# A change to a kernel

A Trainium2 kernel in raw Bass. Each change is traced through the code before it is run; then its result is given, and at the end why.

## The inputs

The reference program's inputs, by name, type and shape:

~~~text
x: float32 [32, 128, 128]
ctx_1024: float32 [32, 128, 128]
mask_BxS2_fk1: float32 [32, 128]
L0_xattn_Wq: float32 [128, 128]
L0_xattn_bq: float32 [128]
L0_xattn_Wk: float32 [128, 128]
L0_xattn_bk: float32 [128]
L0_xattn_Wv: float32 [128, 128]
L0_xattn_bv: float32 [128]
L0_xattn_Wo: float32 [128, 128]
L0_xattn_bo: float32 [128]
L0_ffn_gate_w: float32 [32, 128]
L0_ffn_w1: float32 [32, 128, 96]
L0_ffn_w3: float32 [32, 128, 96]
L0_ffn_w2: float32 [32, 96, 128]
L0_ffn_e_bias: float32 [32]
L1_xattn_Wq: float32 [128, 1024]
L1_xattn_Wk: float32 [128, 1024]
L1_xattn_Wv: float32 [128, 1024]
L1_xattn_Wo: float32 [1024, 128]
L1_ffn_gate_w: float32 [128, 8]
L1_ffn_w1: float32 [8, 128, 64]
L1_ffn_w3: float32 [8, 128, 64]
L1_ffn_w2: float32 [8, 64, 128]
L1_ffn_ws1: float32 [128, 128]
L1_ffn_ws3: float32 [128, 128]
L1_ffn_ws2: float32 [128, 128]
~~~

## The kernel

This version passes the check below. Parts that the changes do not touch are left out, as marked.

~~~python
import concourse.bass as bass
from concourse import mybir
from contextlib import ExitStack
import math
import numpy as np
F32 = mybir.dt.float32
F32R = mybir.dt.float32r
F16 = mybir.dt.float16
ACT = mybir.ActivationFunctionType
ALU = mybir.AluOpType
AX = mybir.AxisListType
B, S, D = 32, 128, 128
P = 128
H = 16
D0, D1 = D // H, 64
GB = 4
G = B // GB
# ... lines 18 to 54 left out
def attention(nc, mem, layer, bank, x_all, ctx_all, const, weights):
    c = Attn(layer)
    RW, HD = c.rows, c.hd
    NF = len(c.fills)
    T4 = GB * P
    def sb(name, shape, dt=F32):
        return mem.enter_context(nc.sbuf_tensor(f"{name}_l{layer}", shape, dt))
    def sem(name):
        return mem.enter_context(nc.semaphore(f"{name}_l{layer}"))
# ... lines 64 to 75 left out
    else:
        q_pad = sb("q_pad", [P, 2, c.nchunk, 4, T4], F16)
# ... lines 78 to 85 left out
    v_hi = sb("v_hi", [P, 2, GB, H, HD + 1], F16)
    v_lo = sb("v_lo", [P, 2, GB, H, HD + 1], F16)
    negmax = sb("negmax", [P, 2, P])
    negmax_t = sb("negmax_t", [P, 2, P], F16)
# ... lines 90 to 97 left out
    s_stats, s_mv, s_var, s_rstd, s_xhat, s_ctx = (sem(n) for n in ("stats", "mv", "var", "rstd", "xhat", "ctx"))
    s_fill, s_upper, s_lower = sem("fill"), sem("upper"), sem("lower")
    s_max_mm, s_max = sem("max_mm"), sem("max")
    s_nmt_mm, s_nmt = sem("nmt_mm"), sem("nmt")
    s_scores, s_exp, s_exp_hi, s_exp_lo = sem("scores"), sem("exp"), sem("exp_hi"), sem("exp_lo")
    s_pv, s_den, s_rden, s_att = sem("pv"), sem("den"), sem("rden"), sem("att")
    s_att_mm, s_att_t, s_out_mm, s_x = sem("att_mm"), sem("att_t"), sem("out_mm"), sem("x")
    s_set, s_vcol, s_qrow = sem("set"), sem("vcol"), sem("qrow")
    s_apart = sem("apart")
# ... lines 107 to 118 left out
    with nc.Block() as block:
        @block.tensor
        def _(pe):
            def fill(g, parity, i):
# ... lines 123 to 143 left out
                elif layer:
                    w_hi, w_lo = weights["wv"]
                    j, half = divmod(n, 2)
                    cols, tok = slice(half * 512, (half + 1) * 512), slice(j * P, (j + 1) * P)
# ... lines 148 to 150 left out
                else:
                    w_hi, w_lo = weights["wv"]
                    for j in range(GB):
                        oj, tok = o[:, j * D:(j + 1) * D], slice(j * P, (j + 1) * P)
# ... lines 155 to 159 left out
            def maxima(u, g, parity, t, wait):
# ... lines 161 to 165 left out
                tok = slice(j * P, (j + 1) * P)
                for i, (ch, row, _) in enumerate(c.unit(r)):
                    rows = slice(row, row + RW)
# ... lines 169 to 172 left out
            def transpose_maxima(b, j, wait):
# ... lines 174 to 176 left out
                nc.tensor.transpose(bank[TR_BANK][:, 0:P], negmax[:, j % 2, :], ident[:]).then_inc(s_nmt_mm, 1)
            def scores(u, b, parity, s, wait):
                j, r = divmod(s, NU)
                if r == 0:
                    pe.wait_ge(s_nmt, b + 1)
                if wait:
                    pe.wait_ge(s_exp_hi, u - 1)
                tok = slice(j * P, (j + 1) * P)
# ... lines 185 to 187 left out
                for i, (ch, row, _) in enumerate(c.unit(r)):
                    rows = slice(row, row + RW)
                    o = bank[T_BANK[r % 2]][:, i * P:(i + 1) * P]
                    if layer:
# ... lines 192 to 194 left out
                        nc.tensor.matmul(o, k_b[rows, parity, ch, tok], qa, start=False, stop=False)
                    sel = const["sel"][rows, (4 * r + i if layer == 0 else ch), :]
                    last_ = nc.tensor.matmul(o, sel, negmax_t[rows, j % 2, :], start=False, stop=layer == 1 or i == 3)
                last_.then_inc(s_scores, 1)
            def values(u, g, parity, s, wait):
                j, r = divmod(s, NU)
# ... lines 201 to 207 left out
                for i, (_, _, h) in enumerate(c.unit(r)):
                    o = bank[PV_BANK][:, i * (HD + 1):(i + 1) * (HD + 1)]
                    q = slice(i * P, (i + 1) * P)
                    nc.tensor.matmul(o, p_hi[:, r, q], v_hi[:, parity, j, h, :], start=True, stop=False)
                    nc.tensor.matmul(o, p_hi[:, r, q], v_lo[:, parity, j, h, :], start=False, stop=False)
                    last_ = nc.tensor.matmul(o, p_lo[:, r, q], v_hi[:, parity, j, h, :], start=False, stop=True)
                last_.then_inc(s_pv, 1)
# ... lines 215 to 222 left out
            def out(b):
                pe.wait_ge(s_att_t, b * c.natt + c.natt)
                n = H * HD // P
# ... lines 226 to 241 left out
            def body(g, parity, first, last):
                for s in range(US):
                    j, r = divmod(s, NU)
# ... lines 245 to 266 left out
            def tail():
                for n in range(LAG, 0, -1):
                    values(B * NU - n, G - 1, 1, US - n, wait=True)
# ... lines 270 to 274 left out
        def _(act):
            def fill(g, parity, i):
# ... lines 277 to 279 left out
                if kind in "xc":
                    nc.scalar.activation((x_hi if kind == "x" else c_hi)[:, :], o[:, :],
                                         ACT.Copy).then_inc(s_upper, 1)
                elif kind in "qk" and layer == 0:
                    m = "qk".index(kind)
                    nc.scalar.activation(rounded_qk[:, m, :], o[:, :], ACT.Identity,
                                         scale=const["low"][:, m:m + 1],
                                         bias=weights["low_bias"][:, 4 * m + n:4 * m + n + 1]).then_inc(s_upper, 1)
                elif kind in "qk":
                    nc.scalar.activation((q_a if kind == "q" else k_a)[:, parity, n, :], o[:, :],
                                         ACT.Copy).then_inc(s_upper, 1)
                elif layer:
                    j, half = divmod(n, 2)
                    nh = H // 2
                    nc.scalar.activation(v_hi[:, parity, j, half * nh:(half + 1) * nh, 0:HD],
                                         o[:, :].rearrange("p (h d) -> p h d", d=HD), ACT.Copy,
                                         scale=mask_g[:, parity, j:j + 1]).then_inc(s_upper, 1)
                else:
                    nc.scalar.activation(v_hi[:, parity, :, :, 0:HD].rearrange("p j h d -> p (j h) d"),
                                         o[:, :].rearrange("p (h d) -> p h d", d=HD), ACT.Copy).then_inc(s_upper, 1)
            def transposed_maxima(b, j):
                act.wait_ge(s_nmt_mm, b + 1)
                nc.scalar.activation(negmax_t[:, j % 2, :], bank[TR_BANK][:, 0:P], ACT.Copy).then_inc(s_nmt, 1)
            def exponentials(u, r, wait):
                act.wait_ge(s_scores, u + 1)
                if wait:
                    act.wait_ge(s_pv, u - NU + 1)
                nc.scalar.activation(probs[:, r, :], bank[T_BANK[r % 2]][:, :], ACT.Exp,
                                     scale=c.scale, bias=lift[:, :]).then_inc(s_exp, 1)
                nc.scalar.activation(p_hi[:, r, :], bank[T_BANK[r % 2]][:, :], ACT.Exp,
                                     scale=c.scale, bias=lift[:, :]).then_inc(s_exp_hi, 1)
            def transposed_att(b, n):
                act.wait_ge(s_att_mm, b * c.natt + n + 1)
                width = 512 if layer else P
                nc.scalar.activation(att_t[:, n * 512:n * 512 + width], bank[TR_BANK][:, 0:width],
                                     ACT.Copy).then_inc(s_att_t, 1)
# ... lines 316 to 322 left out
            def body(g, parity, first, last):
                for s in range(US):
                    j, r = divmod(s, NU)
# ... lines 326 to 345 left out
        def _(dve):
            def statistics(g):
                for j in range(GB):
                    last_ = nc.vector.bn_stats(stats[:, j, :], x_all[:, bass.ds((g * GB + j) * D, D)])
                last_.then_inc(s_stats, 1)
                dve.wait_ge(s_stats, g + 1)
                dve.sem_inc(s_apart, 1)
                for j in range(GB):
                    last_ = nc.vector.bn_aggr(meanvar[:, j, :], stats[:, j, :])
                last_.then_inc(s_mv, 1)
            def normalise(g):
                dve.wait_ge(s_rstd, g + 1)
                for j in range(GB):
                    last_ = nc.vector.tensor_scalar(xhat[:, j, :], x_all[:, bass.ds((g * GB + j) * D, D)],
                                                    meanvar[:, j, 0:1], rstd[:, j:j + 1],
                                                    ALU.subtract, ALU.mult)
                last_.then_inc(s_xhat, 1)
            def fill(g, parity, i):
# ... lines 364 to 366 left out
                if kind in "xc":
                    hi, lo = (x_hi, x_lo) if kind == "x" else (c_hi, c_lo)
                    last_ = nc.vector.tensor_tensor(lo[:, :], o[:, :], hi[:, :].bitcast(F32), ALU.subtract)
                elif kind in "qk" and layer == 0:
                    m = "qk".index(kind)
                    last_ = nc.vector.scalar_tensor_tensor(
                        q_row[:, :] if kind == "q" else k_a[:, parity, n, :], o[:, :],
                        weights["bias"][:, 4 * m + n:4 * m + n + 1], rounded_qk[:, m, :], ALU.add, ALU.subtract)
                    if kind == "q":
                        last_.then_inc(s_qrow, 1)
                        dve.wait_ge(s_qrow, g * c.nchunk + n + 1)
                        for part in range(4):
                            last_ = nc.vector.tensor_scalar(q_pad[:, parity, n, part, :], q_row[:, :],
                                                            const["quarter"][:, part:part + 1], None, ALU.mult)
                elif kind in "qk":
                    hi, lo = (q_a, q_b) if kind == "q" else (k_a, k_b)
                    last_ = nc.vector.tensor_tensor(lo[:, parity, n, :], o[:, :], hi[:, parity, n, :], ALU.subtract)
                elif layer:
                    j, half = divmod(n, 2)
                    heads = slice(half * (H // 2), (half + 1) * (H // 2))
                    last_ = nc.vector.scalar_tensor_tensor(
                        v_lo[:, parity, j, heads, 0:HD], o[:, :].rearrange("p (h d) -> p h d", d=HD),
                        mask_g[:, parity, j:j + 1], v_hi[:, parity, j, heads, 0:HD], ALU.mult, ALU.subtract)
                else:
                    last_ = nc.vector.tensor_tensor(
                        v_lo[:, parity, :, :, 0:HD].rearrange("p j h d -> p (j h) d"),
                        o[:, :].rearrange("p (h d) -> p h d", d=HD),
                        v_hi[:, parity, :, :, 0:HD].rearrange("p j h d -> p (j h) d"), ALU.subtract)
                last_.then_inc(s_lower, 1)
            def maxima(u, t):
                j, r = divmod(t, NU)
                dve.wait_ge(s_max_mm, u + 1)
                m0 = 4 * r if layer == 0 else c.unit(r)[0][1] + c.unit(r)[0][0]
                nc.vector.tensor_reduce(negmax[:, j % 2, m0:m0 + 4],
                                        bank[M_BANK[t % 2]][:, :].rearrange("p (a b) -> p a b", b=P),
                                        AX.X, ALU.max, negate=True).then_inc(s_max, 1)
            def attention_out(u, j, r):
                dve.wait_ge(s_pv, u + 1)
# ... lines 405 to 410 left out
                if layer == 0:
                    dst = att[:, j % 2, h0 * HD:(h0 + 4) * HD].rearrange("p (h d) -> p h d", d=HD)
                else:
                    dst = att[:, j % 2, :].rearrange("p (c n d) -> p c n d", n=c.npart, d=HD)
                    dst = dst[:, h0 // c.npart:h0 // c.npart + 4, h0 % c.npart, :]
                nc.vector.tensor_tensor(dst, o[:, :, 0:HD],
                                        rden[:, r % 2, :].unsqueeze(2).broadcast_to([P, 4, HD]),
# ... lines 418 to 422 left out
            def prologue():
                nc.vector.memset(negmax[:, :, :], 0.0)
                nc.vector.memset(v_lo[:, :, :, :, HD], 0.0)
                if layer == 0:
                    nc.vector.memset(v_hi[:, :, :, :, HD], 1.0)
                nc.vector.memset(lift[:, :], LN_LIFT).then_inc(s_set, 1)
                dve.wait_ge(s_set, 1)
                statistics(0)
# ... lines 431 to 435 left out
            def body(g, parity, first, last):
                for s in range(US):
                    j, r = divmod(s, NU)
                    b, u = g * GB + j, g * US + s
                    prev = not (first and j == 0)
                    if s == 0 and not last:
                        statistics(g + 1)
# ... lines 443 to 460 left out
        def _(pool):
            def deviation(g):
                pool.wait_ge(s_mv, g + 1)
                nc.gpsimd.tensor_tensor(vareps[:, :], meanvar[:, :, 1], const["eps"][:, :].broadcast_to([P, GB]),
                                        ALU.add).then_inc(s_var, 1)
                pool.wait_ge(s_var, (2 if layer else 1) * g + 1)
                nc.gpsimd.tensor_tensor((invdev if layer else rstd)[:, :], vareps[:, :],
                                        const["power"][:, :].broadcast_to([P, GB]),
# ... lines 469 to 474 left out
            def context(g, parity, wait, values=False):
# ... lines 476 to 483 left out
                nc.gpsimd.tensor_tensor(ctxm[:, :, :], step_tiles(ctx_all, g).rearrange("p (j d) -> p j d", d=D),
                                        columns.unsqueeze(2).broadcast_to([P, GB, D]),
                                        ALU.mult).then_inc(s_ctx, 1)
                if values:
                    pool.wait_ge(s_pv, US * (g - 1))
                    pool.sem_inc(s_apart, 1)
                nc.gpsimd.tensor_copy(mask_g[:, parity, :], columns)
                nc.gpsimd.tensor_copy(v_hi[:, parity, :, :, HD],
                                      columns.unsqueeze(2).broadcast_to([P, GB, H])).then_inc(s_vcol, 1)
            def lower_probs(u, r):
                pool.wait_ge(s_exp_hi, u + 1)
                nc.gpsimd.tensor_tensor(p_lo[:, r, :], probs[:, r, :], p_hi[:, r, :],
                                        ALU.subtract).then_inc(s_exp_lo, 1)
            def prologue():
                context(0, 0, wait=False)
                deviation(0)
            def body(g, parity, first, last):
                for s in range(US):
                    if s == 0 and not last:
                        deviation(g + 1)
                    lower_probs(g * US + s, s % NU)
# ... lines 505 to 523 stand in the diff
        return mem.enter_context(nc.sbuf_tensor(f"{name}_a0", shape, dt))
    def sem(name):
        return mem.enter_context(nc.semaphore(f"{name}_a0"))
    ident = const["ident"]
    xhat = sb("xhat", [P, GB, D])
    stats, meanvar = sb("stats", [P, GB, 6]), sb("meanvar", [P, GB, 2])
    vareps, rstd = sb("vareps", [P, GB]), sb("rstd", [P, GB])
# ... lines 531 to 548 stand in the diff
    s_rden, s_att, s_att_mm, s_att_t, s_out, s_x = (sem(n) for n in ("rden", "att", "att_mm", "att_t", "out", "x"))
# ... lines 550 to 597 stand in the diff
                    last_ = nc.tensor.matmul(T_BANK[:, 2 * (s % 2) + r % 2, :], k_x[:, par, r, tok], q_pad[:, par, r, :, tok],
                                             start=True, stop=True)
                last_.then_inc(s_sc, 1)
# ... lines 601 to 607 stand in the diff
                    pe.wait_ge(s_max, s)
                for r in (2 * j, 2 * j + 1):
                    for i in range(4):
                        last_ = nc.tensor.matmul(M_BANK[:, r % 2, i * P:(i + 1) * P], q_pad[:, par, r, i, tok],
                                                 k_x[:, par, r, tok], start=True, stop=True)
                last_.then_inc(s_mm, 1)
            def transpose_maxima(b, s):
                pe.wait_ge(s_max, 2 * b + 2)
                if n := fills_before(s):
                    pe.wait_ge(s_lo, n)
# ... lines 618 to 624 stand in the diff
                if j == 0 and b:
                    pe.wait_ge(s_x, b)
                for r in (2 * j, 2 * j + 1):
                    for i in range(4):
                        h = 4 * r + i
                        o = PV[:, h * (D0 + 1):(h + 1) * (D0 + 1)]
                        q = slice((4 * (r % 2) + i) * P, (4 * (r % 2) + i + 1) * P)
                        hi, lo = v_hi[:, par, b % GB, h, :], v_lo[:, par, b % GB, h, :]
# ... lines 633 to 635 left out
                last_.then_inc(s_pv, 1)
# ... lines 637 to 643 left out
            def fill(s):
                g, kind = fill_of(s)
                n = 5 * g + kind
                if n:
                    pe.wait_ge(s_lo, n)
                b = (s + LM0 - 2) // 2
                if 0 <= b < B:
                    pe.wait_ge(s_nmt, b + 1)
                if kind == 0:
                    pe.wait_ge(s_xhat, g + 1)
                if kind < 2:
                    for t in range(GB):
                        src = xhat[:, t, :] if kind == 0 else ctx_all[:, (g * GB + t) * D:(g * GB + t + 1) * D]
                        last_ = nc.tensor.transpose(F_BANK[:, t * P:(t + 1) * P], src, ident[:])
                elif kind < 4:
                    w_hi, w_lo = w["wq" if kind == 2 else "wk"]
                    m_hi, m_lo = (x_hi, x_lo) if kind == 2 else (c_hi, c_lo)
                    nc.tensor.matmul(F_BANK, w_hi[:, :], m_hi[:, :], start=True, stop=False)
                    nc.tensor.matmul(F_BANK, w_hi[:, :], m_lo[:, :], start=False, stop=False)
                    last_ = nc.tensor.matmul(F_BANK, w_lo[:, :], m_hi[:, :], start=False, stop=True)
                else:
                    w_hi, w_lo = w["wv"]
                    for t in range(GB):
                        o, tok = F_BANK[:, t * D:(t + 1) * D], slice(t * P, (t + 1) * P)
                        nc.tensor.matmul(o, c_hi[:, tok], w_hi[:, :], start=True, stop=False)
                        nc.tensor.matmul(o, c_hi[:, tok], w_lo[:, :], start=False, stop=False)
                        last_ = nc.tensor.matmul(o, c_lo[:, tok], w_hi[:, :], start=False, stop=True)
                last_.then_inc(s_fill, 1)
            for s in range(FIRST, LAST):
                even = s % 2 == 0
                if 0 <= s < NP:
                    scores(s)
                if not even and 0 <= s - 2 < NP:
                    values(s - 2)
                if even and 0 <= s + LM0 - 2 < NP:
                    transpose_maxima((s + LM0 - 2) // 2, s)
                if 0 <= s + LM0 < NP:
                    maxima(s + LM0)
                if even and 0 <= s - 4 < NP:
                    project((s - 4) // 2)
                if fill_of(s):
                    fill(s)
                if even and 0 <= s - 2 < NP:
                    values(s - 2)
                if not even and 0 <= s - 3 < NP:
                    transpose_att((s - 3) // 2)
        @block.scalar
        def _(act):
            def fill(s):
                g, kind = fill_of(s)
                n = 5 * g + kind
                act.wait_ge(s_fill, n + 1)
                if kind < 2:
# ... lines 697 to 710 stand in the diff
                even = s % 2 == 0
                if even and 0 <= s - 4 < NP:
                    b = (s - 4) // 2
                    act.wait_ge(s_att_mm, b + 1)
                    if b:
                        act.wait_ge(s_out, b)
                    nc.scalar.activation(att_t[:, :], ATT_T, ACT.Copy).then_inc(s_att_t, 1)
                if 0 <= s < NP:
                    act.wait_ge(s_sc, s + 1)
                    if s >= 2:
                        act.wait_ge(s_plo, s - 1)
                    if s >= RING0:
                        act.wait_ge(s_pv, s - RING0 + 1)
                    pair = T_BANK[:, 2 * (s % 2):2 * (s % 2) + 2, :].rearrange("p a n -> p (a n)")
                    nc.scalar.activation(probs[:, s % 2, :], pair, ACT.Exp, scale=scale)
                    nc.scalar.activation(p_hi[:, s % RING0, :], pair, ACT.Exp, scale=scale).then_inc(s_exp_hi, 1)
# ... lines 727 to 735 stand in the diff
        def _(dve):
            def statistics(g):
                for t in range(GB):
                    last_ = nc.vector.bn_stats(stats[:, t, :], x_all[:, (g * GB + t) * D:(g * GB + t + 1) * D])
                last_.then_inc(s_stats, 1)
                dve.wait_ge(s_stats, g + 1)
                if g:
                    dve.wait_ge(s_xhat, g)
                for t in range(GB):
                    last_ = nc.vector.bn_aggr(meanvar[:, t, :], stats[:, t, :])
                last_.then_inc(s_mv, 1)
            def lower(s):
                g, kind = fill_of(s)
                n = 5 * g + kind
                dve.wait_ge(s_hi, n + 1)
                if kind < 2:
                    hi, lo = (x_hi, x_lo) if kind == 0 else (c_hi, c_lo)
                    last_ = nc.vector.tensor_tensor(lo[:, :], F_BANK, hi[:, :].bitcast(F32), ALU.subtract)
                elif kind < 4:
                    m = kind - 2
                    t = (q_hl, k_hl)[m]
                    last_ = nc.vector.scalar_tensor_tensor(t[:, 1, :], F_BANK, w["bias"][:, m:m + 1], t[:, 0, :],
# ... lines 758 to 766 stand in the diff
                dve.wait_ge(s_mm, s + 1)
                if j == 0 and b >= 2:
                    dve.wait_ge(s_nmt_mm, b - 1)
                nc.vector.tensor_reduce(negmax[:, b % 2, 8 * j:8 * j + 8], M_BANK.rearrange("p r (i k) -> p (r i) k", k=P),
                                        AX.X, ALU.max, negate=True).then_inc(s_max, 1)
            def normalise(b):
                dve.wait_ge(s_pv, 2 * b + 2)
                o = PV[:, 0:H * (D0 + 1)].rearrange("p (h d) -> p h d", d=D0 + 1)
                nc.vector.reciprocal(rden[:, :], o[:, :, D0]).then_inc(s_rden, 1)
# ... lines 776 to 778 left out
                nc.vector.tensor_tensor(att[:, :].rearrange("p (h d) -> p h d", d=D0), o[:, :, 0:D0],
                                        rden[:, :].unsqueeze(2).broadcast_to([P, H, D0]),
# ... lines 781 to 785 left out
            nc.vector.memset(nothing[:, :], 0.0)
            nc.vector.memset(k_x[:, :, :, :], 1.0)
            nc.vector.memset(q_pad[:, 0, :, :, :], 0.0).then_inc(s_clear, 1)
            nc.vector.memset(v_lo[:, :, :, :, D0], 0.0)
            nc.vector.memset(v_hi[:, :, :, :, D0], 1.0).then_inc(s_set, 1)
            dve.wait_ge(s_set, 1)
            statistics(0)
            for s in range(FIRST, LAST):
                even = s % 2 == 0
                if not even and 0 <= s - 3 < NP:
                    normalise((s - 3) // 2)
                if 0 <= s + LM0 < NP:
                    maxima(s + LM0)
                if even and 0 <= s - 4 < NP:
# ... lines 800 to 807 stand in the diff
                pool.wait_ge(s_mv, g + 1)
                nc.gpsimd.tensor_tensor(vareps[:, :], meanvar[:, :, 1], const["eps"][:, :].broadcast_to([P, GB]),
                                        ALU.add).then_inc(s_var, 1)
                pool.wait_ge(s_var, g + 1)
                nc.gpsimd.tensor_tensor(rstd[:, :], vareps[:, :], const["power"][:, :].broadcast_to([P, GB]),
                                        ALU.pow).then_inc(s_rstd, 1)
                pool.wait_ge(s_rstd, g + 1)
                if g:
                    pool.wait_ge(s_fill, 5 * (g - 1) + 1)
                for t in range(GB):
                    last_ = nc.gpsimd.tensor_scalar(xhat[:, t, :], x_all[:, (g * GB + t) * D:(g * GB + t + 1) * D],
# ... lines 819 to 828 stand in the diff
                                            ALU.subtract).then_inc(s_plo, 1)
def load_and_split(nc, mem, pairs, plain):
    widest = max(hi.shape[1] for _, hi, _ in pairs)
    stage = [mem.enter_context(nc.sbuf_tensor(f"stage_{nc.next_id()}", [P, widest], F32)) for _ in range(2)]
    s_in = [mem.enter_context(nc.semaphore(f"staged_{nc.next_id()}")) for _ in pairs]
    s_plain = mem.enter_context(nc.semaphore(f"plain_{nc.next_id()}"))
    s_hi = mem.enter_context(nc.semaphore(f"split_upper_{nc.next_id()}"))
    s_lo = mem.enter_context(nc.semaphore(f"split_lower_{nc.next_id()}"))
    with nc.Block() as block:
        @block.sync
        def _(sp):
            for n, (src, hi, _) in enumerate(pairs):
                if n >= 2:
                    sp.wait_ge(s_lo, n - 1)
                sp.dma_start(shaped(stage[n % 2][:, 0:hi.shape[1]], src), src).then_inc(s_in[n], 16)
            for src, dst in plain:
                sp.dma_start(dst, src).then_inc(s_plain, 16)
            if plain:
                sp.wait_ge(s_plain, 16 * len(plain))
        @block.scalar
        def _(act):
            for n, (_, hi, _) in enumerate(pairs):
                act.wait_ge(s_in[n], 16)
                nc.scalar.activation(hi, stage[n % 2][:, 0:hi.shape[1]], ACT.Copy).then_inc(s_hi, 1)
        @block.vector
        def _(dve):
            for n, (_, hi, lo) in enumerate(pairs):
                dve.wait_ge(s_hi, n + 1)
                nc.vector.tensor_tensor(lo, stage[n % 2][:, 0:hi.shape[1]], hi.bitcast(F32),
                                        ALU.subtract).then_inc(s_lo, 1)
# ... lines 859 to 862 left out
def layer0_weights(nc, mem, bank, const, d, w, raw):
    s_raw, s_mm, s_hi, s_lo = (mem.enter_context(nc.semaphore(n)) for n in ("raw_in", "turned", "split_hi", "split_lo"))
    with nc.Block() as block:
        @block.sync
        def _(sp):
            for n in ("wq", "wk", "wv", "wo", "gate", "bv", "bo"):
                sp.dma_start(raw[n], d[n]).then_inc(s_raw, 16)
            sp.dma_start(w["bias"][:, 0:1], d["bq"]).then_inc(s_raw, 16)
            sp.dma_start(w["bias"][:, 1:2], d["bk"]).then_inc(s_raw, 16)
            sp.wait_ge(s_raw, 16 * 9)
        split = [("wq", P), ("wk", P), ("wv", P), ("gate", E0)]
        @block.tensor
        def _(pe):
            pe.wait_ge(s_raw, 16 * 9)
            for n, (name, rows) in enumerate(split + [("wo", P)]):
                nc.tensor.transpose(bank[n][:, 0:rows], raw[name], const["ident"][0:rows, 0:rows]).then_inc(s_mm, 1)
# ... lines 879 to 881 left out
        def _(act):
            for n, (name, width) in enumerate(split):
                act.wait_ge(s_mm, n + 1)
                nc.scalar.activation(w[name][0][:, :], bank[n][:, 0:width], ACT.Copy).then_inc(s_hi, 1)
            act.wait_ge(s_mm, 5)
            nc.scalar.activation(w["wo"][:, :], bank[4][:, 0:P], ACT.Copy).then_inc(s_hi, 1)
        @block.vector
        def _(dve):
            for n, (name, width) in enumerate(split):
                dve.wait_ge(s_hi, n + 1)
                nc.vector.tensor_tensor(w[name][1][:, :], bank[n][:, 0:width], w[name][0][:, :].bitcast(F32),
                                        ALU.subtract).then_inc(s_lo, 1)
            dve.wait_ge(s_mm, 6)
            nc.vector.tensor_tensor(w["bo"][0:1, :], bank[5][0:1, 0:D], raw["bo"], ALU.add)
def ffn(nc, mem, layer, bank, x_all, const, w, out):
# ... lines 897 to 901 left out
    def sb(name, shape, dt=F32):
        return mem.enter_context(nc.sbuf_tensor(f"{name}_f{layer}", shape, dt))
    def sem(name):
        return mem.enter_context(nc.semaphore(f"{name}_f{layer}"))
    def early(name, shape, dt=F32):
        return routing.enter_context(nc.sbuf_tensor(f"{name}_f{layer}", shape, dt))
# ... lines 908 to 924 left out
    s_stats, s_mv, s_var, s_rstd, s_xhat = (sem(n) for n in ("stats", "mv", "var", "rstd", "xhat"))
    s_tr, s_up, s_low, s_route = sem("tr"), sem("up"), sem("low"), sem("route")
# ... lines 927 to 931 left out
    with nc.Block() as block:
        @block.tensor
        def _(pe):
# ... lines 935 to 944 left out
            for g in range(G):
# ... lines 946 to 953 left out
            logits(G - 1, 0)
        @block.scalar
        def _(act):
            for g in range(G):
                act.wait_ge(s_tr, g + 1)
                nc.scalar.activation(x_hi[:, g * 512:(g + 1) * 512], bank[g % 2][:, :], ACT.Copy).then_inc(s_up, 1)
            act.wait_ge(s_route, G)
# ... lines 961 to 965 left out
        def _(dve):
# ... lines 967 to 974 left out
            def lower(g):
                dve.wait_ge(s_up, g + 1)
                nc.vector.tensor_tensor(x_lo[:, g * 512:(g + 1) * 512], bank[g % 2][:, :],
                                        x_hi[:, g * 512:(g + 1) * 512].bitcast(F32), ALU.subtract).then_inc(s_low, 1)
            norm(0)
            for g in range(G):
                if g + 1 < G:
# ... lines 982 to 985 left out
                for t in range(nt):
                    last_ = nc.vector.tensor_scalar(xhat[:, g % 2, t, :],
                                                    x_all[:, (g * nt + t) * D:(g * nt + t + 1) * D],
                                                    meanvar[:, g % 2, t, 0:1], rstd[:, g % 2, t:t + 1],
                                                    ALU.subtract, ALU.mult)
# ... lines 991 to 993 left out
            lower(G - 1)
        @block.gpsimd
        def _(pool):
            for g in range(G):
# ... lines 998 to 1001 left out
                nc.gpsimd.tensor_tensor(rstd[:, g % 2, :], vareps[:, g % 2, :],
                                        const["power"][:, :].broadcast_to([P, nt]), ALU.pow).then_inc(s_rstd, 1)
    s_c, s_ct, s_cu = sem("choice"), sem("comb_tr"), sem("comb_up")
    s_comb = sem("comb")
    with nc.Block() as block:
        @block.vector
        def _(dve):
# ... lines 1009 to 1017 left out
            if layer == 0:
                after(nc.vector.tensor_tensor(biased[:, :, 0:ne], score[:, :, :],
                                              w["ebias"][:, :].unsqueeze(1).broadcast_to([P, B, ne]), ALU.add))
# ... lines 1021 to 1034 left out
            for h in range(2):
                if layer:
                    nc.vector.memset(comb[:, :, h * half + ne:h * half + half], 1.0)
                last_ = nc.vector.tensor_tensor(comb[:, :, h * half:h * half + ne], score[:, :, :],
                                                total[:, :].unsqueeze(2).broadcast_to([P, B, ne]), ALU.mult)
            last_.then_inc(s_comb, 1)
            for g in range(G):
                dve.wait_ge(s_cu, g + 1)
                nc.vector.tensor_tensor(comb_t[0:2 * half, g * 512:(g + 1) * 512], bank[g % 2][0:2 * half, :],
                                        comb_up[:, g % 2, :].bitcast(F32), ALU.subtract).then_inc(s_ct, 1)
        @block.tensor
        def _(pe):
            pe.wait_ge(s_comb, 1)
            for g in range(G):
# ... lines 1049 to 1055 left out
        def _(act):
            for g in range(G):
                act.wait_ge(s_tr, G + g + 1)
                if g >= 2:
                    act.wait_ge(s_ct, g - 1)
                nc.scalar.activation(comb_up[:, g % 2, :], bank[g % 2][0:2 * half, :], ACT.Copy,
# ... lines 1062 to 1070 left out
    s_g, s_silu, s_u, s_cm, s_a, s_wh, s_wl, s_y, s_yt, s_ytr, s_x, s_hid = (
        sem(n) for n in ("gate_mm", "silu", "up_mm", "comb_mm", "weighed", "weighed_hi", "weighed_lo", "down", "y_t",
                         "y_tr", "x", "hid"))
    s_store = sem("store")
    GATE, UP, CB, YB, TB = [bank[0], bank[1]], [bank[2], bank[3]], [bank[4], bank[5]], bank[6], bank[7]
    def steps(loop, body):
        body(0, 0, True)
        body(1, 1, False)
        with loop(1, G // 2) as pair:
            body(2 * pair, 0, False)
            body(2 * pair + 1, 1, False)
    with nc.Block() as block:
        @block.tensor
        def _(pe):
            def up(g, k, parity, first):
# ... lines 1086 to 1090 left out
                for (hi, lo), dst, done in ((w["w1"], GATE[n], s_g), (w["w3"], UP[n], s_u)):
                    if done is s_u and not (first and k < 2):
                        pe.wait_ge(s_hid, g * nc_ + k - 1)
                    nc.tensor.matmul(dst[:, :], hi[:, a], x1, start=True, stop=False)
                    nc.tensor.matmul(dst[:, :], lo[:, a], x1, start=False, stop=False)
                    nc.tensor.matmul(dst[:, :], hi[:, a], x2, start=False, stop=True).then_inc(done, 1)
# ... lines 1097 to 1129 left out
            for k in range(nc_ - 2, nc_):
                down(G - 1, k, 1, False)
            back(G - 1, 1, False)
        @block.scalar
        def _(act):
            def upper(g, k, parity, first):
# ... lines 1136 to 1139 left out
                nc.scalar.activation(w_hi[:, slot, :], weighted[:, (parity * nc_ + k) % 2, :],
                                     ACT.Copy).then_inc(s_wh, 1)
            def result(g, parity, first):
# ... lines 1143 to 1145 left out
                nc.scalar.activation(y_t[:, parity, :], YB[:, :], ACT.Copy).then_inc(s_yt, 1)
# ... lines 1147 to 1160 left out
            upper(G - 1, nc_ - 1, 1, False)
            result(G - 1, 1, False)
        @block.vector
        def _(dve):
# ... lines 1165 to 1183 left out
            add(G - 1)
        @block.gpsimd
        def _(pool):
            def body(g, parity, first):
                for k in range(nc_):
                    n, slot = g * nc_ + k, (parity * nc_ + k) % ring
                    pool.wait_ge(s_wh, n + 1)
                    nc.gpsimd.tensor_tensor(w_lo[:, slot, :], weighted[:, (parity * nc_ + k) % 2, :],
                                            w_hi[:, slot, :].bitcast(F32), ALU.subtract).then_inc(s_wl, 1)
            steps(pool.Fori, body)
        if out is not None:
            @block.sync
            def _(sp):
                for g in range(G):
                    sp.wait_ge(s_x, g + 1)
                    sp.dma_start(out[:, g * GB:(g + 1) * GB, :],
                                 x_all[:, g * GB * D:(g + 1) * GB * D].rearrange("p (b d) -> p b d", d=D)).then_inc(s_store, 16)
                sp.wait_ge(s_store, 16 * G)
def program(nc, a, out, spill):
    with ExitStack() as mem:
        def sb(name, shape, dt=F32):
            return mem.enter_context(nc.sbuf_tensor(name, shape, dt))
        psum = mem.enter_context(nc.psum_tensor("psum", [P, 8, 512], F32))
        bank = [psum[:, i, :] for i in range(8)]
# ... lines 1208 to 1220 left out
        with nc.Block() as block:
            @block.sync
            def _(sp):
                for dst, src in ((const["ident"][:, :], a["c_ident"]), (maskt[:, :], a["mask_BxS2_fk1"]),
# ... lines 1225 to 1229 left out
                    sp.dma_start(dst, src).then_inc(s_in, 16)
# ... lines 1231 to 1244 left out
        with ExitStack() as scope:
            def sc(name, shape, dt=F32):
                return scope.enter_context(nc.sbuf_tensor(name, shape, dt))
            w = {n: (sc(f"{n}0_hi", [P, P], F32R), sc(f"{n}0_lo", [P, P], F32R)) for n in ("wq", "wk", "wv")}
            w |= {"wo": sc("wo0", [P, D]), "bias": sc("bias0", [P, 2]), "bo": bo0, "gate": gate0}
            raw = {n: sc(f"raw_{n}", [P, P])[:, :] for n in ("wq", "wk", "wv", "wo")}
            raw |= {"gate": sc("raw_gate", [E0, P])[:, :], "bv": sc("raw_bv", [P, 1])[:, :], "bo": sc("raw_bo", [1, D])[:, :]}
            layer0_weights(nc, scope, bank, const,
                           {"wq": a["L0_xattn_Wq"], "wk": a["L0_xattn_Wk"], "wv": a["L0_xattn_Wv"],
                            "wo": a["L0_xattn_Wo"], "gate": a["L0_ffn_gate_w"],
                            "bq": a["L0_xattn_bq"].unsqueeze(1), "bk": a["L0_xattn_bk"].unsqueeze(1),
                            "bv": a["L0_xattn_bv"].unsqueeze(1), "bo": a["L0_xattn_bo"].unsqueeze(0)}, w, raw)
            attention0(nc, scope, psum, x_all, ctx_all, const, w, spill)
        with ExitStack() as scope:
            def sc(name, shape, dt=F32):
                return scope.enter_context(nc.sbuf_tensor(name, shape, dt))
# ... lines 1261 to 1274 left out
        with ExitStack() as scope:
            def sc(name, shape, dt=F32):
                return scope.enter_context(nc.sbuf_tensor(name, shape, dt))
            w = {n: (sc(f"{n}1_hi", [P, H * D1], F32R), sc(f"{n}1_lo", [P, H * D1], F32R)) for n in ("wq", "wk", "wv")}
            w["wo"] = sc("wo1", [P, H * D1 // P, D])
            const["sel"] = scope.enter_context(nc.sbuf_tensor("sel1", [P, 8, P], F16))
# ... lines 1281 to 1287 left out
        with ExitStack() as scope:
            def sc(name, shape, dt=F32):
                return scope.enter_context(nc.sbuf_tensor(name, shape, dt))
# ... lines 1291 to 1309 left out
def round_constant(nc, mem, t, name, dram):
    raw = mem.enter_context(nc.sbuf_tensor(name + "_raw", list(t.shape), F32))
    s = mem.enter_context(nc.semaphore(name + "_in"))
    with nc.Block() as block:
        @block.sync
        def _(sp):
            sp.dma_start(raw[:], dram).then_inc(s, 16)
        @block.scalar
        def _(act):
            act.wait_ge(s, 16)
            nc.scalar.activation(t[:], raw[:], ACT.Copy)
def constants():
    f = np.float32
    ident = np.eye(P, dtype=f)
    rows = np.arange(P)
    sel1 = np.zeros((P, 8, P), f)
    for m in range(8):
        sel1[rows % 64 == m, m, :] = 1
# ... lines 1328 to 1337 left out
            "c_pick0": pick0, "c_pick1": pick1,
            "c_low_comb0": (np.arange(64) >= 32).astype(f)[:, None],
            "c_low_comb1": (np.arange(32) >= 16).astype(f)[:, None]}
def kernel(**inputs):
    import concourse.bacc as bacc
    from concourse.bass_utils import run_bass_kernel_spmd
    nc = bacc.Bacc("TRN2", target_bir_lowering=False, num_devices=1)
    arrays = {n: np.ascontiguousarray(v) for n, v in inputs.items()}
# ... lines 1346 to 1352 stand in the diff
~~~

## The check

Each version is built for the chip and then run in the instruction-level simulator with its race detector on. The run must end, and the outputs must be finite and agree with the reference within bounds. A version can fail by a data race, a semaphore race, a deadlock, NaN or inf, wrong values, a read of memory that it has not written, or a refusal by the build. The simulator fills memory that was never written with NaN and refuses most reads of bytes that still belong to an earlier tile.

## Change 1, to the kernel above

~~~diff
--- before.py
+++ after.py
@@ -505,19 +505,21 @@
                     if s == 0 and not last:
                         context(g + 1, 1 - parity, wait=True, values=not first)
             steps(pool.Fori, prologue, body, lambda: None)
-LM0 = 4
+LM0 = 6
 RING0 = 4
-SPREADS = 21
+FILL0 = 14
+NB0 = 3
+SPREADS = 13
 def fill_of(s):
-    g, at = divmod(s + 11, 8)
+    g, at = divmod(s + FILL0, 8)
     if at < 5 and 0 <= g < G:
         return g, at
     return None
 def fills_before(s):
-    return sum(1 for t in range(-11, s) if fill_of(t))
+    return sum(1 for t in range(-FILL0, s) if fill_of(t))
 def attention0(nc, mem, psum, x_all, ctx_all, const, w, dram):
     NP = 2 * B
-    FIRST, LAST = -11, NP + 4
+    FIRST, LAST = -FILL0, NP + 4
     scale = float(np.float32(1.0) / np.sqrt(np.float32(D0)))
     lifted = LN_LIFT / scale
     def sb(name, shape, dt=F32):
@@ -531,18 +533,20 @@
     x_hi, x_lo = sb("x_hi", [P, 512], F32R), sb("x_lo", [P, 512], F32R)
     c_hi, c_lo = sb("c_hi", [P, 512], F32R), sb("c_lo", [P, 512], F32R)
     q_hl, k_hl = sb("q_hl", [P, 2, 512], F16), sb("k_hl", [P, 2, 512], F16)
-    q_pad, k_x = sb("q_pad", [P, 2, 4, 4, 512], F16), sb("k_x", [P, 2, 4, 512], F16)
-    nothing = sb("nothing", [1, 512], F16)
-    v_hi, v_lo = sb("v_hi", [P, 2, GB, H, D0 + 1], F16), sb("v_lo", [P, 2, GB, H, D0 + 1], F16)
-    negmax, negmax_t = sb("negmax", [P, 2, H]), sb("negmax_t", [H, 2, P], F16)
+    q_pad, k_x = sb("q_pad", [P, NB0, 4, 4, 512], F16), sb("k_x", [P, NB0, 4, 512], F16)
+    nothing = sb("nothing", [1, 1536], F16)
+    v_hi, v_lo = sb("v_hi", [P, NB0, GB, H, D0 + 1], F16), sb("v_lo", [P, NB0, GB, H, D0 + 1], F16)
+    negmax, negmax_t = sb("negmax", [P, 2, H]), sb("negmax_t", [H, 4, P], F16)
     probs = sb("probs", [P, 2, 1024])
     p_hi, p_lo = sb("p_hi", [P, RING0, 1024], F16), sb("p_lo", [P, RING0, 1024], F16)
     rden, att, att_t = sb("rden", [P, H]), sb("att", [P, D]), sb("att_t", [P, D])
+    narrow_q, narrow_k = dram
     T_BANK, M_BANK, PV, F_BANK = psum[:, 0:4, :], psum[:, 4:6, :], psum[:, 6, :], psum[:, 7, :]
     ATT_T, OUT = PV[:, 144:272], PV[:, 272:400]
     s_set, s_stats, s_mv, s_var, s_rstd, s_xhat = (sem(n) for n in ("set", "stats", "mv", "var", "rstd", "xhat"))
     s_fill, s_hi, s_lo = sem("fill"), sem("hi"), sem("lo")
-    s_spill, s_spread, s_row = sem("spill"), sem("spread"), (sem("row_even"), sem("row_odd"))
+    s_spill_q, s_spill_k, s_spread = sem("spill_q"), sem("spill_k"), sem("spread")
+    s_row = [sem(f"row_{n}") for n in range(4)]
     s_clear = sem("clear")
     s_mm, s_max, s_nmt_mm, s_nmt = sem("max_mm"), sem("max"), sem("nmt_mm"), sem("nmt")
     s_sc, s_exp_hi, s_plo, s_pv = sem("scores"), sem("exp_hi"), sem("p_lo"), sem("pv")
@@ -550,48 +554,55 @@
     with nc.Block() as block:
         @block.sync
         def _(sp):
-            def spill(g, m):
-                sp.wait_ge(s_lo, 5 * g + 3 + m)
-                if g:
-                    sp.wait_ge(s_spread, SPREADS * 16 * (g - 1) + (17 * 16 if m == 0 else SPREADS * 16))
-                sp.dma_start(dram[m, g % 2], (q_hl, k_hl)[m][:, :, :]).then_inc(s_spill, 16)
-            def spread(g, m):
-                sp.wait_ge(s_spill, 32 * g + 16 * m + 16)
+            def spill_queries(g):
+                sp.wait_ge(s_lo, 5 * g + 3)
                 if g >= 2:
-                    sp.wait_ge(s_sc, 8 * (g - 2) + 8)
-                halves = dram[m, g % 2].rearrange("(r p) l n -> l p r n", p=32)
-                if m == 0:
-                    for t in range(4):
-                        for i in range(4):
-                            skip = int(t == 3 and i == 0)
-                            dst = q_pad[32 * i + t + 4 * skip:32 * i + 32:4, g % 2, :, i, :]
-                            sp.dma_start(dst, halves[t // 2, 8 * i + skip:8 * i + 8]).then_inc(s_spread, 16)
-                    rows = q_pad[3:4, g % 2, :, :, :].rearrange("o r i n -> o (r i) n")
-                    sp.dma_start(rows, nothing[:, :].unsqueeze(1).broadcast_to([1, H, 512])).then_inc(s_spread, 16)
-                else:
-                    for t in range(4):
-                        skip = int(t == 3)
-                        sp.dma_start(k_x[t + 4 * skip::4, g % 2, :, :], halves[t % 2, skip:32]).then_inc(s_spread, 16)
+                    sp.wait_ge(s_spread, SPREADS * 16 * (g - 1))
+                sp.dma_start(narrow_q[g % 2], q_hl[:, :, :]).then_inc(s_spill_q, 16)
+            def spill_keys(g):
+                sp.wait_ge(s_lo, 5 * g + 4)
+                sp.dma_start(narrow_k[g % 2], k_hl[:, :, :]).then_inc(s_spill_k, 16)
+            def spread_queries(g):
+                sp.wait_ge(s_spill_q, 16 * g + 16)
+                if g >= NB0:
+                    sp.wait_ge(s_sc, 8 * (g - NB0) + 8)
+                halves = narrow_q[g % 2].rearrange("(r i d) l n -> i (d l) r n", r=4, i=4)
+                for i in range(4):
+                    for t in range(2):
+                        sp.dma_start(q_pad[32 * i + t:32 * i + 32:2, g % NB0, :, i, :], halves[i]).then_inc(s_spread, 16)
+                others = q_pad[3:4, g % NB0, :, 1:4, :].rearrange("o r i n -> o r (i n)")
+                sp.dma_start(others, nothing[:, :].unsqueeze(1).broadcast_to([1, 4, 1536])).then_inc(s_spread, 16)
+            def spread_keys(g):
+                sp.wait_ge(s_spill_k, 16 * g + 16)
+                halves = narrow_k[g % 2].rearrange("(r p) l n -> l p r n", p=32)
+                for t in range(4):
+                    skip = int(t == 3)
+                    sp.dma_start(k_x[t + 4 * skip::4, g % NB0, :, :], halves[t % 2, skip:32]).then_inc(s_spread, 16)
             def maxima_row(b):
                 sp.wait_ge(s_nmt, b + 1)
                 tok = slice(b % GB * P, (b % GB + 1) * P)
-                dst = q_pad[3:4, b // GB % 2, :, :, tok].rearrange("o r i n -> o (r i) n")
-                sp.dma_start(dst, negmax_t[:, b % 2, :]).then_inc(s_row[b % 2], 16)
-            sp.wait_ge(s_clear, 2)
+                dst = q_pad[3:4, b // GB % NB0, :, :, tok].rearrange("o r i n -> o (r i) n")
+                sp.dma_start(dst, negmax_t[:, b % 4, :]).then_inc(s_row[b % 4], 16)
+            sp.wait_ge(s_clear, 3)
             for s in range(FIRST, LAST):
                 if s % 2 == 0 and 0 <= s + LM0 - 2 < NP:
                     maxima_row((s + LM0 - 2) // 2)
-                if (f := fill_of(s - 1)) and f[1] in (2, 3):
-                    spread(f[0], f[1] - 2)
-                if (f := fill_of(s)) and f[1] in (2, 3):
-                    spill(f[0], f[1] - 2)
+                g, at = divmod(s + FILL0, 8)
+                if at == 3 and 0 <= g < G:
+                    spill_queries(g)
+                if at == 4 and 0 <= g < G:
+                    spill_keys(g)
+                if at == 5 and 0 <= g < G:
+                    spread_queries(g)
+                if at == 6 and 0 <= g < G:
+                    spread_keys(g)
         @block.tensor
         def _(pe):
             def scores(s):
                 b, j = divmod(s, 2)
                 tok = slice(b % GB * P, (b % GB + 1) * P)
-                par = b // GB % 2
-                pe.wait_ge(s_row[b % 2], 16 * (b // 2 + 1))
+                par = b // GB % NB0
+                pe.wait_ge(s_row[b % 4], 16 * (b // 4 + 1))
                 if s >= 2:
                     pe.wait_ge(s_exp_hi, s - 1)
                 for r in (2 * j, 2 * j + 1):
@@ -601,7 +612,7 @@
             def maxima(s):
                 b, j = divmod(s, 2)
                 tok = slice(b % GB * P, (b % GB + 1) * P)
-                par = b // GB % 2
+                par = b // GB % NB0
                 if s % 8 == 0:
                     pe.wait_ge(s_spread, SPREADS * 16 * (s // 8 + 1))
                 if s >= 1:
@@ -618,7 +629,7 @@
                 nc.tensor.transpose(F_BANK[0:H, 0:P], negmax[:, b % 2, :], ident[:]).then_inc(s_nmt_mm, 1)
             def values(s):
                 b, j = divmod(s, 2)
-                par = b // GB % 2
+                par = b // GB % NB0
                 if s % 8 == 0:
                     pe.wait_ge(s_lo, 5 * (s // 8) + 5)
                 pe.wait_ge(s_plo, s + 1)
@@ -697,14 +708,16 @@
                     nc.scalar.activation((x_hi if kind == 0 else c_hi)[:, :], F_BANK, ACT.Copy).then_inc(s_hi, 1)
                 elif kind < 4:
                     m = kind - 2
-                    if g:
-                        act.wait_ge(s_spill, 32 * (g - 1) + 16 * m + 16)
+                    if g and m == 0:
+                        act.wait_ge(s_spill_q, 16 * g)
+                    if g and m == 1:
+                        act.wait_ge(s_spill_k, 16 * g)
                     nc.scalar.activation((q_hl, k_hl)[m][:, 0, :], F_BANK, ACT.Identity,
                                          bias=w["bias"][:, m:m + 1]).then_inc(s_hi, 1)
                 else:
-                    if g >= 2:
-                        act.wait_ge(s_pv, 8 * (g - 2) + 8)
-                    nc.scalar.activation(v_hi[:, g % 2, :, :, 0:D0].rearrange("p j h d -> p (j h) d"),
+                    if g >= NB0:
+                        act.wait_ge(s_pv, 8 * (g - NB0) + 8)
+                    nc.scalar.activation(v_hi[:, g % NB0, :, :, 0:D0].rearrange("p j h d -> p (j h) d"),
                                          F_BANK.rearrange("p (h d) -> p h d", d=D0), ACT.Copy).then_inc(s_hi, 1)
             act.wait_ge(s_set, 1)
             for s in range(FIRST, LAST):
@@ -727,9 +740,9 @@
                 if even and 0 <= s + LM0 - 2 < NP:
                     b = (s + LM0 - 2) // 2
                     act.wait_ge(s_nmt_mm, b + 1)
-                    if b >= 2:
-                        act.wait_ge(s_row[b % 2], 16 * (b // 2))
-                    nc.scalar.activation(negmax_t[:, b % 2, :], F_BANK[0:H, 0:P], ACT.Copy, bias=lifted).then_inc(s_nmt, 1)
+                    if b >= 4:
+                        act.wait_ge(s_row[b % 4], 16 * (b // 4))
+                    nc.scalar.activation(negmax_t[:, b % 4, :], F_BANK[0:H, 0:P], ACT.Copy, bias=lifted).then_inc(s_nmt, 1)
                 if fill_of(s):
                     fill(s)
         @block.vector
@@ -758,9 +771,9 @@
                                                            ALU.add, ALU.subtract)
                 else:
                     last_ = nc.vector.tensor_tensor(
-                        v_lo[:, g % 2, :, :, 0:D0].rearrange("p j h d -> p (j h) d"),
+                        v_lo[:, g % NB0, :, :, 0:D0].rearrange("p j h d -> p (j h) d"),
                         F_BANK.rearrange("p (h d) -> p h d", d=D0),
-                        v_hi[:, g % 2, :, :, 0:D0].rearrange("p j h d -> p (j h) d"), ALU.subtract)
+                        v_hi[:, g % NB0, :, :, 0:D0].rearrange("p j h d -> p (j h) d"), ALU.subtract)
                 last_.then_inc(s_lo, 1)
             def maxima(s):
                 b, j = divmod(s, 2)
@@ -800,8 +813,8 @@
                     add((s - 4) // 2)
                 if fill_of(s):
                     lower(s)
-                if s % 8 == 2 and (s + 14) // 8 < G:
-                    statistics((s + 14) // 8)
+                if s % 8 == 7 and (s + 17) // 8 < G:
+                    statistics((s + 17) // 8)
         @block.gpsimd
         def _(pool):
             def normal(g):
@@ -819,10 +832,11 @@
                                                     meanvar[:, t, 0:1], rstd[:, t:t + 1], ALU.subtract, ALU.mult)
                 last_.then_inc(s_xhat, 1)
             nc.gpsimd.memset(q_pad[:, 1, :, :, :], 0.0).then_inc(s_clear, 1)
+            nc.gpsimd.memset(q_pad[:, 2, :, :, :], 0.0).then_inc(s_clear, 1)
             normal(0)
             for s in range(FIRST, LAST):
-                if s % 8 == 3 and (s + 13) // 8 < G:
-                    normal((s + 13) // 8)
+                if s % 8 == 0 and (s + 16) // 8 < G:
+                    normal((s + 16) // 8)
                 if 0 <= s < NP:
                     pool.wait_ge(s_exp_hi, s + 1)
                     nc.gpsimd.tensor_tensor(p_lo[:, s % RING0, :], probs[:, s % 2, :], p_hi[:, s % RING0, :],
@@ -1346,7 +1360,8 @@
     arrays.update(constants())
     args = {n: nc.dram_tensor(n, v.shape, F32, kind="ExternalInput").ap() for n, v in arrays.items()}
     out = nc.dram_tensor("out", (B, S, D), F32, kind="ExternalOutput").ap()
-    spill = nc.dram_tensor("spill", (2, 2, P, 2, 512), F16, kind="Internal").ap()
+    spill = (nc.dram_tensor("narrow_q", (2, P, 2, 512), F16, kind="Internal").ap(),
+             nc.dram_tensor("narrow_k", (2, P, 2, 512), F16, kind="Internal").ap())
     program(nc, args, out, spill)
     r = run_bass_kernel_spmd(nc, [arrays], core_ids=[0])
     return r.results[0]["out"]
~~~

### Trace

1. Hunks in order.
   - Constants: `LM0` 4→6, `FILL0` 14, `NB0` 3, `SPREADS` 13; `fill_of`, `fills_before` and `FIRST` shift from -11 to -14.
   - Buffers: `q_pad`, `k_x`, `v_hi`, `v_lo` get three slots; `negmax_t` gets four; `nothing` grows to 1536; `dram` splits in two.
   - Semaphores: `s_spill` splits into `s_spill_q` and `s_spill_k`; `s_row` becomes four.
   - Sync engine: spills and spreads are rewritten, with new steps and `s_clear` 3.
   - PE: `par` is mod 3, and `s_row[b % 4]` is used.
   - ACT and DVE: slots and waits are renamed; `statistics` moves to s%8==7.
   - Pool: one more memset; `normal` moves to s%8==0.
   - Host: two DRAM tensors replace one.

2. Does the query spread place the same rows? `"(r i d) l n -> i (d l) r n"` with r=4, i=4 gives d=8. The d stride is 1024 and the l stride 512, so (d l) merges into 16 steps of 512. Destination `q_pad[32 * i + t:32 * i + 32:2, ...]` has 16 partitions, and row 32i+4d+2l+t holds half l. The old form put half t//2 at row 32i+4d+t, so the layouts agree. For i=0, row 3 now holds a low half of q instead of zero. `k_x` row 3 stays 1.0, so the maximum of heads 4r is shifted by a small amount equal for all keys. `maxima_row` overwrites row 3 before scores, and softmax ignores a common shift. The values survive.

3. Is `others` legal and disjoint? `q_pad[3:4, slot, :, 1:4, :]` becomes [1, 4, 1536], and the source broadcast has the same shape. Spreads with i≥1 start at partition 32, and the i=0 spread writes only column block 0. There are 8+1+4 = 13 DMAs per group, which equals `SPREADS`.

4. Can `s_spread >= 208*(g+1)` be met by group g+1's increments? The spread of g+1 needs `s_lo` for its kind 2, whose PE fill stands at step 8(g+1)+2-14 = 8g-4. PE runs `maxima(8g)` at step 8g-6 and waits for 208(g+1) there. So the spread of g+1 is issued only after group g's spread has landed: g=0 gives steps -6 and -4. The wait is exact.

5. Are the DRAM slots reused safely? `spill_queries(g)` waits for 208(g-1), meaning the spreads of g-2 are done, and `spill_keys(g)` follows on the same sequencer. ACT waits `s_spill_q` or `s_spill_k` at 16g before rewriting `q_hl` or `k_hl`. The Sync engine waits for each spill before its spread, so spills do not overlap within a semaphore.

6. Slot reuse of `q_pad` and `k_x`: `s_sc >= 8(g-3)+8` covers all scores of g-3, which come after its maxima and row DMAs. `spread_keys` follows that wait. `s_clear` reaches 3 from one DVE and two Pool memsets, so the zero fill covers slots 0, 1 and 2.

7. Do the shifted statistics still feed the fills? `statistics(1)` runs at s=-9, `normal(1)` at s=-8 and fill kind 0 of g=1 at s=-6. For g=7 the steps are 39, 40 and 42. `normal(g)` needs `s_fill` 5(g-1)+1, from PE step 8g-22. No cycle appears.

8. `negmax_t` slots: ACT waits `s_row[b % 4]` at 16*(b//4) before rewriting, so row b-4 has been read. PE waits 16*(b//4+1). Each of the four semaphores has one DMA in flight at most.

9. F_BANK is shared by fills and by `transpose_maxima`. Who protects the ACT read `nc.scalar.activation(negmax_t[:, b % 4, :], F_BANK[0:H, 0:P], ...)` from the next transpose? The transpose waits only for `s_max` 2b+2 and for `s_lo` of earlier fills. A `fill(s)` waits `s_nmt`, but only on steps that have a fill.

10. Fill steps are now 8g-14 to 8g-10, that is s%8 in 2..6. Steps 0 and 1 have none. With `LM0` = 6, transposes run at even s with b=(s+4)/2: b=2 at s=0, b=3 at s=2. PE's order from the first to the second is scores(0), transpose(2), maxima(6), scores(1), maxima(7), scores(2), transpose(3). `values`, `project` and `transpose_att` have not started before that point, so their unseen lines do not matter here.

11. Does any PE wait in that stretch imply that ACT finished the read for b=2, `s_nmt` 3?
    - scores(2) waits `s_row[1]` at 16, the row of b=1, which implies only `s_nmt` 2.
    - scores(2) waits `s_exp_hi` 1, the exponential of s=0. ACT issues that before the b=2 copy in the same step, so it says nothing about the copy.
    - transpose(3) waits `s_max` 8. DVE `maxima(6)` and `maxima(7)` wait `s_mm` and `s_nmt_mm` 2. Those are PE increments, with no ACT completion past b=2's copy.
    - `s_lo` 10 is the lower of fill s=-2, whose fill needed `s_nmt` 2 only.

    None closes it.

12. Did the old distance close it? With `LM0` 4, the transpose at s handled b=(s+2)/2, and scores(s+2) waited for the row of that same b, so `s_nmt` b+1 held before the next transpose. With 6, scores lags one block behind that. The removed protection has no replacement at s=2.

13. What happens there? PE writes F_BANK partitions 0–15, columns 0–127, while ACT may still be reading the same bytes for b=2. The Trainium skill's PSUM page says a TensorE write and a ScalarE read of one bank and quadrant must be ordered by semaphore, as the hardware does not arbitrate. The gap recurs at each s=8k+2, and after the last fill at s=46 no fill waits `s_nmt` at all.

14. Remaining places. `v_hi` reuse waits `s_pv` 8(g-3)+8, and three slots match it. ACT's wait for `s_pv` and `s_plo` is unchanged. SBUF grows by about 25 KiB; the total cannot be formed from the printed lines, but the printed large buffers leave room. No deadlock was found: every wait points to an earlier step.

15. Weighing: numbers, counts and buffer reuse hold, except for the F_BANK write-after-read between `transpose_maxima(b)` and ACT's copy of b-1 on steps without a fill. The missing order holds on every schedule, so the race detector is expected to report it first, around s=2, whether or not the values suffer.

Verdict before the run: it fails with a data race (chance of passing: 5 in 100).

### Result

The version failed with a data race.

~~~text
PsumBankConflict: PSUM bank conflict (core 0): PE WRITE(psum) and the earlier Activation READ(psum) both use PSUM bank 7, partitions 0-31, and nothing orders them: the earlier instruction is Activation instruction #20 and engine PE is only synchronized with Activation instructions through #19.
Prior Instruction I-3434 : ACT Activation wait:S[nmt_mm_a0]>=3 out=[dt.float16@negmax_t_a0_set+256:[[512, 16], [1, 128]]] in=[dt.float32@psum_set+3584:[[4096, 16], [1, 128]], 11.763097922939412, 1, 0] func=ActivationFunctionType.Copy  update:S[nmt_a0]++1
Current Instruction I-540 :  PE Matmult wait:S[lo_a0]>=10 out=[dt.float32@psum_set+3584:[[4096, 16], [1, 128]]] in=[dt.float32@ident_set:[[128, 128], [1, 128]], dt.float32@negmax_a0_set+16:[[32, 128], [1, 16]]] start_tensor_calc=True stop_tensor_calc=True is_transpose=True tile_size=(128, 32) tile_position=(0, 0)  update:S[nmt_mm_a0]++1
~~~

## Trying a fix

Steps 9 to 12 found it: I-3434 is ACT's `negmax_t` copy of b=2 (`nmt_mm_a0` 3), I-540 PE's transpose of b=3 (`lo_a0` 10), both on bank 7; PE knows Activation only through #19, not #20. The repair must make each transpose wait for the preceding copy.

~~~diff
--- before.py
+++ after.py
@@ -627,4 +627,6 @@
                 if n := fills_before(s):
                     pe.wait_ge(s_lo, n)
+                if b:
+                    pe.wait_ge(s_nmt, b)
                 nc.tensor.transpose(F_BANK[0:H, 0:P], negmax[:, b % 2, :], ident[:]).then_inc(s_nmt_mm, 1)
             def values(s):
~~~

`s_nmt` at b means the copies of blocks 0 to b-1 are complete, so together with the `s_lo` wait for the earlier fills every transpose, with or without a fill before it, follows the last ACT read of `F_BANK`. The awaited copy stands two steps earlier and needs only earlier PE steps and the row of b-5, so no cycle is expected. No buffer or count changes. A fault later in the run, hidden so far, is the main remaining risk. Chance of passing: 85 in 100.

The patched version passed the check.

The pass confirms that ordering each transpose after the preceding copy clears the reported conflict and brings no deadlock in the simulator; the patched version was not run on a chip. The patch cures the fault, giving up the overlap of that transpose, and of the PE work issued behind it, with the copy. The forecast's "needs only earlier PE steps and the row of b-5" fits the copy's own waits; ACT, issuing in order, first meets others, such as Pool's `s_plo`.

## Why change 1 failed

In the passing kernel `LM0 = 4` meant that `scores(s+2)` waited for the row of the block transposed at s, so ACT's copy had finished before the next transpose. That wait was meant for `q_pad` and guarded `F_BANK` as well.

The rule comes from the message and the Trainium skill's PSUM page: a TensorE write and a ScalarE read of one bank and quadrant must be ordered through semaphores; an overlap raises an error, and the read mostly returns wrong data. A chip is exposed to harm too (not run).

The trace in hindsight. Steps 9 to 13 decided it, with the exact pair and s=2.

Step 11, "DVE `maxima(6)` and `maxima(7)` wait `s_mm` and `s_nmt_mm` 2": only `maxima(6)` waits for `s_nmt_mm`, since `if j == 0 and b >= 2` excludes `maxima(7)`. The conclusion stands.

Step 14, "every wait points to an earlier step": ACT's `s_nmt_mm` b+1 and, on even steps, the fill's `s_nmt` b+1 point to work of the same step, earlier in issue order. The patched version shows no deadlock.

Its pass also supports, for the simulator, the spread layout and slot reuse of steps 2 to 8, and settles the space doubt of step 14. The recurrences at 8k+2 in step 13 are not shown by the run; for later k they cross left-out lines in `project` and `transpose_att`. No second fault showed.

To carry over. When a pipeline lead or fill offset changes, list for each reuse of a shared PSUM bank the wait that proved the previous reader finished, and recheck it at the new distance, also on steps where conditional work that carries such a wait is absent.
